# A change to a kernel

A Trainium2 kernel in raw Bass. Each change is traced through the code before it is run; then its result is given, and at the end why.

## The kernel

This version passes the check below. Parts that the changes do not touch are left out, as marked.

~~~python
from contextlib import ExitStack
import numpy as np
import concourse.bass as bass
from concourse import mybir
F32 = mybir.dt.float32
F32R = mybir.dt.float32r
BF16 = mybir.dt.bfloat16
I32 = mybir.dt.int32
ALU = mybir.AluOpType
ACT = mybir.ActivationFunctionType
AX_X = mybir.AxisListType.X
B, S, H = 16, 100, 512
N = B * S
# ... lines 14 to 48 left out
def build(nc, d, out):
# ... lines 50 to 52 left out
    def sem(name):
        n_sem[0] += 1
        stage_sems.append(nc.alloc_semaphore(name=f"{name}_{n_sem[0]}"))
        return stage_sems[-1]
# ... lines 57 to 63 left out
    with ctx:
# ... lines 65 to 73 left out
        with ExitStack() as st:
            big = sbuf(st, "big", [P, 2, IT * 2 * G], F32R)
            q_parts = big[:, 0, 0:4 * N].rearrange("p (k t b s) -> p k t b s", k=2, t=2, b=B)
            cctx = q_parts[:, :, 0, :, :].bitcast(F32)
            with ExitStack() as s1:
                q_rows = sbuf(s1, "q_rows", [P, KT, B, S])
                with ExitStack() as s2:
                    kv = sbuf(s2, "kv", [P, 2 * KT, B, S])
                    qkv_chain(nc, sem, sbuf, d, big, q_rows, kv, hT, is_v, con, wcol, flag, ps, ones)
                    end_stage()
                    self_attention(nc, sem, sbuf, d, q_rows, kv, ps, con, ident)
                    end_stage()
                dense_chain(nc, sem, sbuf, d, big, q_rows, q_parts, hT, is_v, con, wcol, flag, ps, ones)
                end_stage()
            cross_attention(nc, sem, sbuf, d, big, q_parts, cctx, ps, con, ident)
            end_stage()
            g_parts = mlp_chain(nc, sem, sbuf, d, hT, is_v, con, wcol, flag, big, ps, ones)
            end_stage()
            am = sbuf(st, "am", [P, 2, B, S])
            memory_attention(nc, sem, sbuf, d, g_parts, am, bank, con, ident)
            end_stage()
            tail_chain(nc, sem, sbuf, d, big, am, hT, con, wcol, ps, ones, out)
def wait_apart(eng, passed, sem, value):
    eng.wait_ge(sem, value)
    eng.sem_inc(passed, 1)
def qkv_chain(nc, sem, sbuf, d, big, q_rows, kv, hT, is_v, con, wcol, flag, ps, ones):
# ... lines 100 to 103 left out
    with ExitStack() as st:
# ... lines 105 to 121 left out
        for m, (h, n) in enumerate(tiles):
# ... lines 123 to 127 left out
        place = {u: (n % 8, n // 8 + 1) for n, u in enumerate(uses)}
# ... lines 129 to 137 left out
        (w_col_loaded, con_loaded, tok_loaded, pos_loaded, step, hot_ready, masks_ready, copied, w_apart, w_high, w_low, w_used, masked, high, low, squared,
         summed, inverse, angles, swapped, sined, cosed) = (
            sem(n) for n in ("w_col_loaded", "con_loaded", "tok_loaded", "pos_loaded", "step", "hot_ready", "masks_ready", "copied", "w_apart", "w_high",
                             "w_low", "w_used", "masked", "high", "low", "squared", "summed", "inverse", "angles", "swapped", "sined",
                             "cosed"))
        x_loaded = [sem("x_loaded") for _ in range(NG)]
        w_loaded = [sem("w_loaded") for _ in range(4)]
        ready, taken = [sem("ready") for _ in range(8)], [sem("taken") for _ in range(8)]
# ... lines 146 to 166 left out
        with nc.Block() as block:
# ... lines 168 to 195 left out
            def _(pe):
# ... lines 197 to 201 left out
                def product(acc, j, e, s, kt, start, stop):
                    for i, (w, part) in enumerate(((whi, 0), (wlo, 0), (whi, 1))):
# ... lines 204 to 239 left out
                for m, (h, n) in enumerate(tiles):
# ... lines 241 to 257 left out
            def _(act):
# ... lines 259 to 299 left out
                for m, (h, n) in enumerate(tiles):
# ... lines 301 to 312 left out
            def _(pool):
# ... lines 314 to 348 left out
                for m, (h, n) in enumerate(tiles):
# ... lines 350 to 366 left out
            def _(dve):
# ... lines 368 to 388 left out
                def rotate(h, n):
                    m = rotated(h, n)
                    for s in range(2):
                        b, k = place["qkv", h, n, s]
                        dve.wait_ge(ready[b], k)
                        if m:
                            b0, k0 = place["qkv", *turning_tiles[m - 1], s]
                            dve.wait_ge(taken[b0], k0)
# ... lines 397 to 431 left out
                for m, (h, n) in enumerate(tiles):
# ... lines 433 to 446 left out
def self_attention(nc, sem, sbuf, d, q_rows, kv, ps, con, ident):
    T = NH // 4
    STEPS = 2 * B
    with ExitStack() as st:
# ... lines 451 to 460 left out
        (c_loaded, c_ready, v_turned, v_ready, scored, maxed, exped, inverted, normed, turned, copied, weighted, stored) = (
            sem(x) for x in ("c_loaded", "c_ready", "v_turned", "v_ready", "scored", "maxed", "exped", "inverted", "normed", "turned",
# ... lines 463 to 536 left out
                    act.activation(v[b % 2][:, :], vb[0:S, 0:H], ACT.Copy).then_inc(v_ready, 1)
                for s in range(STEPS):
                    exponents(s)
                    if s % 2:
                        keep_v(s // 2)
            @block.gpsimd
            def _(pool):
                for s in range(STEPS):
                    pool.wait_ge(inverted, s + 1)
                    pool.tensor_tensor(probs[s % 3][:, :, :], probs[s % 3][:, :, :], rden[s % 2][:, :].unsqueeze(2).to_broadcast([S, 2 * T, S]),
                                       ALU.mult).then_inc(normed, 1)
            @block.vector
            def _(dve):
                def row_max(s):
                    dve.wait_ge(scored, s + 1)
                    if s >= 2:
                        dve.wait_ge(exped, s - 1)
                    dve.tensor_reduce(neg_max[s % 2][:, :].rearrange("p (i t) -> p i t", i=2), scores(s).rearrange("p i (t k) -> p i t k", t=T),
                                      AX_X, ALU.max, negate=True).then_inc(maxed, 1)
                def invert(s):
                    dve.wait_ge(exped, s + 1)
                    if s >= 2:
                        dve.wait_ge(normed, s - 1)
                    dve.reciprocal(rden[s % 2][:, :], den[s % 2][:, :]).then_inc(inverted, 1)
                def copy_turned(s):
                    b = s // 2
                    dve.wait_ge(turned, s + 1)
                    if b >= 2:
                        dve.wait_ge(weighted, b - 1)
                    dve.tensor_copy(probs_t[b % 2][:, s % 2], ps[0:S, 4:6, 0:T * S]).then_inc(copied, 1)
                def store(b):
                    dve.wait_ge(weighted, b + 1)
                    dve.tensor_copy(q_rows[:, :, b, :], xb[:, 0:T * S].rearrange("p (t s) -> p t s", t=T)).then_inc(stored, 1)
                dve.wait_ge(c_loaded, 16)
                dve.tensor_copy(causal[:, :], causal_f.rearrange("p j k -> p (j k)")).then_inc(c_ready, 1)
                dve.tensor_copy(ident_b[:, :], ident[0:S, 0:S]).then_inc(c_ready, 1)
                for s in range(STEPS + 4):
                    if 0 <= s - 2 < STEPS:
                        invert(s - 2)
                    if 0 <= s - 3 < STEPS:
                        copy_turned(s - 3)
                    if s < STEPS:
                        row_max(s)
                    if s >= 5 and s % 2:
                        store((s - 5) // 2)
def cross_attention(nc, sem, sbuf, d, big, q_parts, cctx, ps, con, ident):
    MP = M + 1
    NP = NH // 2
    NQ = NH // 4
    KROWS = 3 * CHD
    STACK = 2 * KROWS
    FULL = STACK + 2
    AHEAD = 3
    FIRST = -14
    with ExitStack() as st:
        def many(n, name, shape, dt=F32):
            return [sbuf(st, f"{name}{i}", shape, dt) for i in range(n)]
        qd = nc.dram_tensor("cross_q", (B, 2, 3, P, S), F32R, kind="Internal").ap()
        kd = nc.dram_tensor("cross_k", (2, 2, 3, P, MP), F32R, kind="Internal").ap()
        od = nc.dram_tensor("cross_o", (P, 2, B, S), F32, kind="Internal").ap()
        w_kv = sbuf(st, "w_kv", [P, 2, 2 * CC])
        k_raw = w_kv[:, :, 0:MP]
        w_hi = sbuf(st, "w_hi", [P, 2, 2 * CC], F32R)
        w_lo = sbuf(st, "w_lo", [P, 2, 2 * CC], F32R)
        ctx_raw = many(2, "ctx_raw", [P, 2, MP])
        ctx_hi, ctx_lo = many(3, "ctx_hi", [P, 2, MP], F32R), many(3, "ctx_lo", [P, 2, MP], F32R)
        k_hi, k_lo = many(2, "k_hi", [P, 2, MP], F32R), many(2, "k_lo", [P, 2, MP], F32R)
        ks = [big[:, 1, i * NP * MP:(i + 1) * NP * MP].rearrange("p (h m) -> p h m", h=NP) for i in range(3)]
        qs = [big[:, 0, 4 * N:4 * N + 2 * NP * S].rearrange("p (t h s) -> p t h s", t=2, h=NP), *many(2, "qs", [P, 2, NP, S], F32R)]
        vs = many(3, "vs", [MK, MT, NH, 2 * CHD])
        neg_max = many(2, "neg_max", [S, 4])
        m_parts = many(2, "m_parts", [S, 4, 32], F32R)
        probs_t = many(2, "probs_t", [MK, MT, 4 * S])
        den, got = sbuf(st, "den", [P, NQ * S]), sbuf(st, "got", [P, NQ * S])
        nrm = [t[:, :] for t in many(2, "nrm", [P, NQ * S])]
        sc, st_ps, ob, mb, xb = ps[:, 0:2, :], ps[:, 2:5, :], ps[:, 5, :], ps[:, 6, :], ps[:, 7, :]
        (w_loaded, w_high, w_ready, ctx_high, ctx_low, x_ready, k_high, k_split, x_taken, scored, maxed, m_high, m_split, max_turned,
         max_placed, shifted, exped, weighted, out_taken, den_moved, inverted, normed, q_filled, k_filled, m_cleared, ones_set, back) = (
            sem(x) for x in ("w_loaded", "w_high", "w_ready", "ctx_high", "ctx_low", "x_ready", "k_high", "k_split", "x_taken", "scored",
                             "maxed", "m_high", "m_split", "max_turned", "max_placed", "shifted", "exped", "weighted", "out_taken",
# ... lines 617 to 623 stand in the diff
                b = (n + lag) // 4
                if n % 4 == phase and 0 <= b < B:
                    out.append((b, r))
            return sorted(out, key=lambda c: c[1])
        order = [c for n in range(FIRST, 4 * B) for c in chunks(n)]
        place = {c: i for i, c in enumerate(order)}
        def natural(w, kt):
            return w[:, kt, 0:CC].rearrange("c (e p d) -> c e d p", e=2, d=CHD)
        def turned(w, kt):
            return w[:, kt, 0:CC].rearrange("c (e d p) -> c e d p", e=2, d=CHD)
        def quad(n):
            return n // NQ, n % NQ
        with nc.Block() as block:
            @block.sync
            def _(sp):
                def load_context(b):
                    if b >= 2:
                        sp.wait_ge(ctx_low, b - 1)
                    sp.dma_start(ctx_raw[b % 2][:, :, :], d["ctx_t"][b]).then_inc(ctx_loaded[b % 2], 16)
# ... lines 643 to 650 stand in the diff
                        sp.wait_ge(k_stacked[(b - 2) % 3], 16 * ((b - 2) // 3 + 1))
# ... lines 652 to 658 stand in the diff
                        sp.dma_start(qs[b % 3][e * KROWS:e * KROWS + KROWS, e, :, :].bitcast(F32),
                                     qd[b, e].rearrange("k (d p) s -> (k d) p s", d=CHD).bitcast(F32)).then_inc(q_stacked[b % 3], 16)
                def stack_keys(b):
                    sp.wait_ge(k_written[b % 2], 48 * (b // 2 + 1))
                    if b >= 3:
                        sp.wait_ge(shifted, NQ * (b - 2))
                    sp.dma_start(ks[b % 3][0:STACK, :, :].bitcast(F32),
                                 kd[b % 2].rearrange("e k (d p) c -> (e k d) p c", d=CHD).bitcast(F32)).then_inc(k_stacked[b % 3], 16)
                def write_rows(b):
                    sp.wait_ge(normed, b + 1)
                    for j in range(4):
                        pp, e = j // 2, j % 2
                        to = od[:, e, b, :].rearrange("(q pp d) s -> pp d q s", pp=2, d=CHD)[pp]
                        sp.dma_start(to, nrm[b % 2][2 * CHD * j:2 * CHD * j + CHD].rearrange("d (q s) -> d q s", q=NQ)).then_inc(o_written[b % 2], 16)
                def fetch_rows(c):
                    for r in range(2):
                        sp.wait_ge(o_written[r], 64 * (2 * c + 2))
                    sp.dma_start(cctx[:, :, 4 * c:4 * c + 4, :], od[:, :, 4 * c:4 * c + 4, :]).then_inc(back, 16)
                sp.dma_start(w_kv[:, :, :], d["w_ckv"]).then_inc(w_loaded, 16)
# ... lines 678 to 698 stand in the diff
                            fetch_rows(b // 4 - 1)
                sp.wait_ge(back, 16 * (B // 4))
            @block.gpsimd
            def _(pool):
                for tile in qs:
                    pool.memset(tile[:, :, :, :].bitcast(F32), 0.0).then_inc(q_filled, 1)
                def split_context(b):
                    pool.wait_ge(ctx_high, b + 1)
                    pool.tensor_tensor(ctx_lo[b % 3][:, :, :], ctx_raw[b % 2][:, :, :], ctx_hi[b % 3][:, :, :].bitcast(F32),
                                       ALU.subtract).then_inc(ctx_low, 1)
                def take_keys(b, r):
                    pool.wait_ge(x_taken, place[b, r] + 1)
                    if b >= 2:
                        pool.wait_ge(k_written[b % 2], 48 * (b // 2))
                    pool.tensor_copy(k_hi[b % 2][:, r, :], k_raw[:, r, :]).then_inc(k_high, 1)
                    pool.wait_ge(k_high, 2 * b + r + 1)
                    pool.tensor_tensor(k_lo[b % 2][:, r, :], k_raw[:, r, :], k_hi[b % 2][:, r, :].bitcast(F32), ALU.subtract).then_inc(k_split, 1)
                def split_max(m):
                    if m == 0:
                        pool.wait_ge(m_cleared, 2)
                    pool.wait_ge(maxed, 2 * m + 2)
                    if m >= 2:
                        pool.wait_ge(max_turned, m - 1)
                    tile = m_parts[m % 2]
                    pool.tensor_copy(tile[:, :, 0], neg_max[m % 2][:, :]).then_inc(m_high, 1)
                    pool.wait_ge(m_high, m + 1)
                    pool.tensor_tensor(tile[:, :, 1], neg_max[m % 2][:, :], tile[:, :, 0].bitcast(F32), ALU.subtract).then_inc(m_split, 1)
                split_context(0)
                for n in range(FIRST, NQ * B):
                    if 0 <= n + AHEAD - 1 < NQ * B:
                        split_max(n + AHEAD - 1)
                    for b, r in chunks(n):
                        if r < 2:
                            take_keys(b, r)
                    if n % NQ == 0 and 1 <= n // NQ + 4 < B:
                        split_context(n // NQ + 4)
            @block.tensor
            def _(pe):
                def make(c):
# ... lines 738 to 743 stand in the diff
                    for kt in range(2):
                        for n, (w, x) in enumerate(((w_hi, hi), (w_lo, hi), (w_hi, lo))):
                            start, stop = kt == 0 and n == 0, kt == 1 and n == 2
                            if r < 2:
                                ins = pe.matmul(xb[:, 0:MP], w[:, kt, r * P:r * P + P], x[:, kt, :], start=start, stop=stop)
                            else:
                                m0 = (r - 2) * (MK - 1)
                                ins = pe.matmul(xb[0:MK, 0:CC], x[:, kt, m0:m0 + MK], w[:, kt, CC:2 * CC], start=start, stop=stop)
                    ins.then_inc(x_ready, 1)
                def score(m, pp):
                    b, q = quad(m)
                    if q == 0 and pp == 0:
                        pe.wait_ge(k_stacked[b % 3], 16 * (b // 3 + 1))
                        pe.wait_ge(q_stacked[b % 3], 32 * (b // 3 + 1))
                    pair = 2 * m + pp
                    if pair:
                        pe.wait_ge(maxed, pair)
                    p = 2 * q + pp
                    for e in range(2):
                        ins = pe.matmul(sc[0:S, e, 0:MP], qs[b % 3][0:STACK, e, p, :], ks[b % 3][0:STACK, p, :], start=True, stop=True)
                    ins.then_inc(scored, 1)
                def turn_max(m):
                    pe.wait_ge(m_split, m + 1)
                    if m:
                        pe.wait_ge(max_placed, m)
                    for j in range(4):
                        ins = pe.matmul(mb[STACK:P, j * S:j * S + S], m_parts[m % 2][:, j, :].bitcast(F32), ident[0:S, 0:S], start=True, stop=True)
                    ins.then_inc(max_turned, 1)
                def shift(n):
                    b, q = quad(n)
                    if n == 0:
                        pe.wait_ge(k_filled, 3)
                    pe.wait_ge(max_placed, n + 1)
                    if n:
                        pe.wait_ge(exped, n)
                    for pp in range(2):
                        p = 2 * q + pp
                        for kt in range(MT):
                            m0 = kt * (MK - 1)
                            ins = pe.matmul(st_ps[0:MK, kt, pp * 2 * S:pp * 2 * S + 2 * S], ks[b % 3][0:FULL, p, m0:m0 + MK],
                                            qs[b % 3][0:FULL, :, p, :], start=True, stop=True)
                    ins.then_inc(shifted, 1)
                def weigh(n):
                    b, q = quad(n)
                    if q == 0:
                        pe.wait_ge(x_taken, place[b, 4] + 1)
                        if b:
                            pe.wait_ge(out_taken, b)
                    if n == 0:
                        pe.wait_ge(ones_set, 3)
                    pe.wait_ge(exped, n + 1)
                    for kt in range(MT):
                        for j in range(4):
                            h = 2 * q + j // 2 + NP * (j % 2)
                            r0 = 2 * CHD * j
# ... lines 799 to 805 stand in the diff
                        score(m, 0)
                    if 0 <= n < NQ * B:
                        shift(n)
                    for c in todo[:1]:
                        make(c)
                    if 0 <= m < NQ * B:
                        score(m, 1)
                    if 0 <= m - 1 < NQ * B:
                        turn_max(m - 1)
                    if 0 <= n - 1 < NQ * B:
                        weigh(n - 1)
                    for c in todo[1:]:
                        make(c)
            @block.scalar
            def _(act):
                def split_context(b):
                    act.wait_ge(ctx_loaded[b % 2], 16 * (b // 2 + 1))
                    if b >= 3:
                        act.wait_ge(x_ready, place[b - 3, 4] + 1)
# ... lines 825 to 830 stand in the diff
                def exp(n):
                    act.wait_ge(shifted, n + 1)
                    if n >= 2:
                        act.wait_ge(weighted, n - 1)
                    act.activation(probs_t[n % 2][:, :, :], st_ps[0:MK, :, 0:4 * S], ACT.Exp).then_inc(exped, 1)
                def place_max(m):
                    b, q = quad(m)
                    act.wait_ge(max_turned, m + 1)
                    act.activation(qs[b % 3][STACK:FULL, :, 2 * q:2 * q + 2, :].rearrange("r e p s -> r p e s"),
                                   mb[STACK:FULL, 0:4 * S].rearrange("r (p e s) -> r p e s", p=2, e=2), ACT.Copy).then_inc(max_placed, 1)
                def take_out(b):
                    act.wait_ge(weighted, NQ * (b + 1))
                    if b:
                        act.wait_ge(normed, b)
                    act.activation(got[:, :], ob[:, 0:NQ * S], ACT.Copy).then_inc(out_taken, 1)
                def take_values(b, r):
                    act.wait_ge(x_ready, place[b, r] + 1)
                    if b >= 3:
                        act.wait_ge(weighted, NQ * (b - 2))
                    act.activation(vs[b % 3][:, r - 2, :, 0:CHD], xb[0:MK, 0:CC].rearrange("p (h e) -> p h e", h=NH), ACT.Copy,
                                   scale=con[0:MK, C_ROW + r - 2:C_ROW + r - 1]).then_inc(x_taken, 1)
                act.wait_ge(w_loaded, 16)
                for kt in range(2):
                    act.activation(turned(w_hi, kt), natural(w_kv, kt), ACT.Copy).then_inc(w_high, 1)
                act.activation(w_hi[:, :, CC:2 * CC], w_kv[:, :, CC:2 * CC], ACT.Copy).then_inc(w_high, 1)
                split_context(0)
                for n in range(FIRST, NQ * B + 2):
                    if n % NQ == 1 and 0 <= n // NQ - 1 < B:
                        take_out(n // NQ - 1)
                    if 0 <= n + 1 < NQ * B:
                        place_max(n + 1)
                    if 0 <= n < NQ * B:
                        exp(n)
                    for b, r in chunks(n):
                        if r < 2:
                            take_keys(b, r)
                        else:
                            take_values(b, r)
                    if n % NQ == 0 and 1 <= n // NQ + 4 < B:
                        split_context(n // NQ + 4)
            @block.vector
            def _(dve):
                def row_max(m, pp):
                    dve.wait_ge(scored, 2 * m + pp + 1)
                    if m >= 2 and pp == 0:
                        dve.wait_ge(m_split, m - 1)
                    dve.tensor_reduce(neg_max[m % 2][:, 2 * pp:2 * pp + 2], sc[0:S, :, 0:M], AX_X, ALU.max, negate=True).then_inc(maxed, 1)
                def move_den(b):
                    dve.wait_ge(out_taken, b + 1)
                    dve.stream_shuffle(den[:, :], got[:, :], [CHD + i % CHD for i in range(32)]).then_inc(den_moved, 1)
                def invert(b):
                    dve.wait_ge(den_moved, b + 1)
                    dve.reciprocal(den[:, :], den[:, :]).then_inc(inverted, 1)
                def normalise(b):
                    dve.wait_ge(inverted, b + 1)
                    if b >= 2:
                        dve.wait_ge(o_written[b % 2], 64 * (b // 2))
                    dve.tensor_tensor(nrm[b % 2], got[:, :], den[:, :], ALU.mult).then_inc(normed, 1)
                dve.wait_ge(w_high, 3)
                for kt in range(2):
                    dve.tensor_tensor(turned(w_lo, kt), natural(w_kv, kt), turned(w_hi, kt).bitcast(F32), ALU.subtract).then_inc(w_ready, 1)
                dve.tensor_tensor(w_lo[:, :, CC:2 * CC], w_kv[:, :, CC:2 * CC], w_hi[:, :, CC:2 * CC].bitcast(F32), ALU.subtract).then_inc(w_ready, 1)
                for tile in m_parts:
                    dve.memset(tile[:, :, :].bitcast(F32), 0.0).then_inc(m_cleared, 1)
                for tile in ks:
                    dve.memset(tile[STACK:P, :, :].bitcast(F32), 1.0).then_inc(k_filled, 1)
                for tile in vs:
                    dve.tensor_copy(tile[:, :, :, CHD:2 * CHD],
                                    con[0:MK, C_ROW:C_ROW + MT].unsqueeze(2).unsqueeze(3).to_broadcast([MK, MT, NH, CHD])).then_inc(ones_set, 1)
                for n in range(FIRST, NQ * B + 3):
                    m, b = n + AHEAD, n // NQ
                    if n % NQ == 2 and 0 <= b - 1 < B:
                        normalise(b - 1)
                    if 0 <= m < NQ * B:
                        row_max(m, 0)
                    if n % NQ == 1 and 0 <= b - 1 < B:
                        move_den(b - 1)
                    if 0 <= m < NQ * B:
                        row_max(m, 1)
                    if n % NQ == 1 and 0 <= b - 1 < B:
                        invert(b - 1)
def mlp_chain(nc, sem, sbuf, d, hT, is_v, con, wcol, flag, big, ps, ones):
# ... lines 913 to 915 left out
    with ExitStack() as st:
# ... lines 917 to 919 left out
        language = sem("language")
# ... lines 921 to 936 left out
        index = {r[:4]: j for j, r in enumerate(ring)}
# ... lines 938 to 952 left out
        place = {u: (n % 8, n // 8 + 1) for n, u in enumerate(uses)}
# ... lines 954 to 969 left out
        number = {q: n for n, q in enumerate(pieces)}
        made_by = {q: sum(r[0] == "gu" for r in pieces[:n]) for n, q in enumerate(pieces)}
# ... lines 972 to 980 left out
        w_high, w_low_v, w_low_p, w_used, made, high, low_v, low_p, squared, s_added, inverse, silu_done, scaled, act_high, act_low, \
            parted, added, stored_high = (
                sem(n) for n in ("w_high", "w_low_v", "w_low_p", "w_used", "made", "high", "low_v", "low_p", "squared", "s_added",
                                 "inverse", "silu_done", "scaled", "act_high", "act_low", "parted", "added", "stored_high"))
        w_loaded = [sem("w_loaded") for _ in range(2)]
        ready, taken = [sem("ready") for _ in range(8)], [sem("taken") for _ in range(8)]
# ... lines 987 to 1018 left out
        with nc.Block() as block:
            @block.sync
            def _(sp):
                for j, r in enumerate(ring):
# ... lines 1023 to 1028 left out
            def _(pe):
# ... lines 1030 to 1037 left out
                def products(acc, j, c0, hi, lo, cols, kts, start, stop, await_pieces=None):
                    ins = None
                    for kt in kts:
# ... lines 1041 to 1043 left out
                        for n, (w, v) in enumerate(((whi, hi), (wlo, hi), (whi, lo))):
# ... lines 1045 to 1075 left out
                def down(h, i):
                    for part, kts in enumerate((range(CUT), range(CUT, IT))):
# ... lines 1078 to 1243 left out
            def _(dve):
# ... lines 1245 to 1318 left out
                def finish(k, h, i, part):
# ... lines 1320 to 1332 left out
                    for n, q in enumerate(todo):
# ... lines 1334 to 1352 left out
def dense_chain(nc, sem, sbuf, d, big, ctx, q_parts, hT, is_v, con, wcol, flag, ps, ones):
    RB = KT * P
    SCALE = 1.0 / float(np.sqrt(CHD))
    SLOTS = 8
    bank = [ps[:, i, 0:G] for i in range(8)]
    with ExitStack() as st:
# ... lines 1359 to 1367 left out
        order = {turn: n for n, turn in enumerate(turns)}
# ... lines 1369 to 1373 left out
        place = {u: (n % 8, n // 8 + 1) for n, u in enumerate(uses)}
        language, vision, queries = (0, 2, 4, 6), (1, 3, 5, 7), (8, 9)
        loads = [language[0], language[1], language[2], language[3], queries[0], queries[1], *vision]
        slot = {j: (n, 1) for n, j in enumerate(loads[:SLOTS])}
        slot.update({vision[2]: (slot[queries[0]][0], 2), vision[3]: (slot[queries[1]][0], 2)})
        split = {j: n + 1 for n, j in enumerate(loads)}
        w_high, w_low, w_apart, high_u, low_u, masked, high_c, low_c, squared, summed, inverse, q_high, q_low = (
            sem(n) for n in ("w_high", "w_low", "w_apart", "high_u", "low_u", "masked", "high_c", "low_c", "squared", "summed", "inverse",
                             "q_high", "q_low"))
        w_loaded = [sem("w_loaded") for _ in range(SLOTS)]
        ready, taken = [sem("ready") for _ in range(8)], [sem("taken") for _ in range(8)]
# ... lines 1385 to 1397 left out
        def query(g, n, part):
            return q_parts[:, n, part, :, g * GP:g * GP + GP]
# ... lines 1400 to 1404 left out
        with nc.Block() as block:
            @block.sync
            def _(sp):
                for j in loads:
                    s, m = slot[j]
# ... lines 1410 to 1413 left out
                for s in range(SLOTS):
                    sp.wait_ge(w_loaded[s], 16 * sum(slot[j][0] == s for j in loads))
            @block.tensor
            def _(pe):
# ... lines 1418 to 1423 left out
                def product(acc, j, kt, hi, lo, start, stop):
                    for i, (w, v) in enumerate(((whi, hi), (wlo, hi), (whi, lo))):
# ... lines 1426 to 1465 left out
            def _(act):
                def split_high(j):
                    s, m = slot[j]
# ... lines 1469 to 1542 left out
            def _(dve):
                def split_low(j):
                    s = slot[j][0]
# ... lines 1546 to 1551 left out
                def set_apart(n):
                    (s, m), l = slot[vision[n]], slot[language[n]][0]
# ... lines 1554 to 1619 left out
def memory_attention(nc, sem, sbuf, d, g_parts, am, bank, con, ident):
    MP = M + 1
    with ExitStack() as st:
# ... lines 1623 to 1630 left out
        loaded, mem_loaded = [sem("loaded"), sem("loaded")], [sem("mem_loaded"), sem("mem_loaded")]
        high, low, g_ready, scored, maxed, exped, turned, copied, weighted, inverted, normed, rows_turned, stored, passed = (
            sem(x) for x in ("high", "low", "g_ready", "scored", "maxed", "exped", "turned", "copied", "weighted", "inverted", "normed",
                             "rows_turned", "stored", "passed"))
        with nc.Block() as block:
# ... lines 1636 to 1671 left out
            def _(pe):
                def score(c, r):
# ... lines 1674 to 1677 left out
                    for kt in range(2):
                        for n, (part, m) in enumerate(((0, hi), (1, hi), (0, lo))):
# ... lines 1680 to 1767 left out
def tail_chain(nc, sem, sbuf, d, big, am, hT, con, wcol, ps, ones, out):
    RB = 2 * KT * P
    bank = [ps[:, i, 0:G] for i in range(8)]
    with ExitStack() as st:
# ... lines 1772 to 1779 left out
        (w_high, w_low, a_high, a_low, h_high, h_low, m_high, copied, opened, gated, fused, squared, s_added, inverse, scaled) = (
            sem(n) for n in ("w_high", "w_low", "a_high", "a_low", "h_high", "h_low", "m_high", "copied", "opened", "gated", "fused",
                             "squared", "s_added", "inverse", "scaled"))
        w_loaded = [sem("w_loaded") for _ in range(2)]
        stored = sem("stored")
        ready, taken = [sem("ready") for _ in range(8)], [sem("taken") for _ in range(8)]
# ... lines 1786 to 1793 left out
        place = {u: (n % 8, n // 8 + 1) for n, u in enumerate(uses)}
# ... lines 1795 to 1803 left out
        with nc.Block() as block:
# ... lines 1805 to 1818 left out
            def _(pe):
# ... lines 1820 to 1824 left out
                def context(g):
                    for n in range(KT):
                        acc = open_bank(("context", g, n))
                        for kt in range(2):
# ... lines 1829 to 1831 left out
                            for i, (w, part) in enumerate(((whi, 0), (wlo, 0), (whi, 1))):
# ... lines 1833 to 1838 left out
                def gates(g):
                    for n in range(KT):
# ... lines 1841 to 1843 left out
                        for kt in range(2 * KT):
# ... lines 1845 to 1851 left out
                            for i, (w, part) in enumerate(((whi, 0), (wlo, 0), (whi, 1))):
# ... lines 1853 to 2045 left out
~~~

## The check

Each version is built for the chip and then run in the instruction-level simulator with its race detector on. The run must end, and the outputs must be finite and agree with the reference within bounds. A version can fail by a data race, a semaphore race, a deadlock, NaN or inf, wrong values, a read of memory that it has not written, or a refusal by the build. The simulator fills memory that was never written with NaN and refuses most reads of bytes that still belong to an earlier tile.

## Change 1, to the kernel above

~~~diff
--- before.py
+++ after.py
@@ -617,7 +617,9 @@
                              "den_moved", "inverted", "normed", "q_filled", "k_filled", "m_cleared", "ones_set", "back"))
         ctx_loaded, k_written, o_written = ([sem(f"{x}{i}") for i in range(2)] for x in ("ctx_loaded", "k_written", "o_written"))
         k_stacked, q_stacked = ([sem(f"{x}{i}") for i in range(3)] for x in ("k_stacked", "q_stacked"))
-        q_written = [sem(f"q_written{i}") for i in range(B // 4)]
+        q_written = [sem(f"q_written{i}") for i in range(B // 4 + 1)]
+        runs = [(0, 1), (1, 4), (4, 8), (8, 12), (12, 16)]
+        run_of = {b: r for r, (b0, b1) in enumerate(runs) for b in range(b0, b1)}
         def chunks(n):
             out = []
             for r, (lag, phase) in enumerate(((14, 2), (12, 0), (7, 1), (5, 3), (5, 3))):
@@ -643,8 +645,9 @@
                 def write_queries(c):
                     for e in range(2):
                         for slot, part in enumerate((0, 0, 1)):
-                            sp.dma_start(qd[4 * c:4 * c + 4, e, slot].rearrange("b r s -> r b s").bitcast(F32),
-                                         q_parts[:, e, part, 4 * c:4 * c + 4, :].bitcast(F32)).then_inc(q_written[c], 16)
+                            b0, b1 = runs[c]
+                            sp.dma_start(qd[b0:b1, e, slot].rearrange("b r s -> r b s").bitcast(F32),
+                                         q_parts[:, e, part, b0:b1, :].bitcast(F32)).then_inc(q_written[c], 16)
                 def write_keys(b):
                     sp.wait_ge(k_split, 2 * b + 2)
                     if b >= 2:
@@ -652,7 +655,7 @@
                     for slot, tile in enumerate((k_hi, k_lo, k_hi)):
                         sp.dma_start(kd[b % 2, :, slot].rearrange("e r c -> r e c").bitcast(F32), tile[b % 2][:, :, :].bitcast(F32)).then_inc(k_written[b % 2], 16)
                 def stack_queries(b):
-                    sp.wait_ge(q_written[b // 4], 96)
+                    sp.wait_ge(q_written[run_of[b]], 96)
                     if b >= 3:
                         sp.wait_ge(shifted, NQ * (b - 2))
                     for e in range(2):
@@ -678,21 +681,24 @@
                 load_context(0)
                 load_context(1)
                 write_queries(0)
-                for b in range(3):
-                    sp.wait_ge(q_filled, b + 1)
-                    stack_queries(b)
+                sp.wait_ge(q_filled, 1)
+                stack_queries(0)
+                write_queries(1)
                 for n in range(FIRST, NQ * B + 2):
                     b, phase = n // NQ, n % NQ
+                    if phase == 2 and 0 <= b + 3 < B:
+                        write_keys(b + 3)
                     if phase == 2 and 2 <= b + 6 < B:
                         load_context(b + 6)
-                    if phase == 2 and 0 <= b + 3 < B:
-                        write_keys(b + 3)
                     if phase == 0 and 0 <= b + 2 < B:
                         stack_keys(b + 2)
+                    if phase == 0 and b in (-2, -1):
+                        sp.wait_ge(q_filled, b + 4)
+                        stack_queries(b + 3)
                     if phase == 0 and 3 <= b + 2 < B:
                         stack_queries(b + 2)
-                    if phase == 3 and b in (-3, -1, 3):
-                        write_queries({-3: 1, -1: 2, 3: 3}[b])
+                    if phase == 3 and b in (-1, 3, 7):
+                        write_queries({-1: 2, 3: 3, 7: 4}[b])
                     if phase == 1 and 0 <= b - 1 < B:
                         write_rows(b - 1)
                         if b % 4 == 0:
@@ -738,6 +744,8 @@
                     b, r = c
                     if r == 0:
                         pe.wait_ge(ctx_low, b + 1)
+                    if c == (0, 2):
+                        pe.wait_ge(w_ready, 3)
                     if place[c]:
                         pe.wait_ge(x_taken, place[c])
                     hi, lo = ctx_hi[b % 3], ctx_lo[b % 3]
@@ -799,7 +807,7 @@
                             ins = pe.matmul(ob[r0:r0 + 2 * CHD, q * S:q * S + S], vs[b % 3][:, kt, h, :],
                                             probs_t[n % 2][:, kt, j * S:j * S + S], start=kt == 0, stop=kt == MT - 1)
                     ins.then_inc(weighted, 1)
-                pe.wait_ge(w_ready, 3)
+                pe.wait_ge(w_ready, 2)
                 for n in range(FIRST, NQ * B + 1):
                     m, todo = n + AHEAD, chunks(n)
                     if 0 <= m < NQ * B:
@@ -825,6 +833,8 @@
                     act.activation(ctx_hi[b % 3][:, :, :], ctx_raw[b % 2][:, :, :], ACT.Copy).then_inc(ctx_high, 1)
                 def take_keys(b, r):
                     act.wait_ge(x_ready, place[b, r] + 1)
+                    if (b, r) == (0, 0):
+                        act.wait_ge(w_ready, 3)
                     if b >= 1:
                         act.wait_ge(k_split, 2 * b + r - 1)
                     act.activation(k_raw[:, r, :], xb[:, 0:MP], ACT.Copy).then_inc(x_taken, 1)
~~~

### Trace

**Step 1. Hunks in order.**
- Hunk 1: `q_written` grows from 4 to 5 semaphores. `runs` and `run_of` are new.
- Hunk 2: `write_queries(c)` moves batches `b0:b1` of `runs[c]` from `q_parts` to `qd`.
- Hunk 3: `stack_queries(b)` waits on `q_written[run_of[b]]`.
- Hunk 4: on SP, only queries 0 are stacked before the loop and run 1 is written there. `write_keys` moves ahead of `load_context`. Queries 1 and 2 are stacked at phase 0 of b = -2 and -1. Runs 2, 3, 4 are written at b = -1, 3, 7.
- Hunks 5 and 6: PE waits `w_ready` 2 at the start and 3 at chunk (0, 2).
- Hunk 7: ACT waits `w_ready` 3 before its first `k_raw` write.

**Step 2. Sizes.** `mb[STACK:P]` and the shuffle of 32 lanes with `CHD + i % CHD` fit CHD = 16, so KROWS = 48, STACK = 96, FULL = 98. CC = 256, NH = 16, NP = 8, NQ = 4. B = 16.

**Step 3. Do the runs cover every batch, and does each count reach 96?** The runs are 0; 1-3; 4-7; 8-11; 12-15, which is 16 batches, each once. Each call issues 2 x 3 DMAs at 16, so 96. Each run has its own semaphore, so no increment of another run can meet its wait. `b0` and `b1` are plain integers. For run 0 both sides are 128 rows x 1 x 100 and for run 1 both are 128 x 3 x 100. The partitions stay in dim 0 of `q_parts`, which is what the Trainium skill on SBUF and DMA asks of an SBUF-side pattern. The shapes agree.

**Step 4. Is each run written before SP waits on it?** SP would hang if it waited for a DMA that it issues later.
- Run 0: written, then `stack_queries(0)`.
- Run 1: before the loop; first wait in `stack_queries(1)` at n = -8.
- Run 2: n = -1 (phase 3, b = -1); `stack_queries(4)` is at b = 2, n = 8.
- Run 3: n = 15; `stack_queries(8)` at n = 24.
- Run 4: n = 31; `stack_queries(12)` at n = 40.
Every write precedes its wait.

**Step 5. Is every batch stacked once?** Batch 0 before the loop. At n = -8, b = -2 gives batch 1 with `q_filled` 2; at n = -4, b = -1 gives batch 2 with `q_filled` 3. The old branch has `3 <= b + 2`, so b = 1, n = 4 gives batch 3, and so on to b = 13 for batch 15. For b = -2 and -1 that branch is false, so nothing doubles. The pool clears qs[0], qs[1], qs[2] in that order, so counts 1, 2, 3 match the tile each DMA writes. `q_stacked[b % 3]` still gains 32 per batch.

**Step 6. `cctx` aliases part 0 of `q_parts`. Can `fetch_rows` overwrite queries not yet read out?** `fetch_rows(0)` runs at n = 17 and writes batches 0-3. Their readers are runs 0 and 1, whose 96 was awaited by SP at `stack_queries(0)` and at n = -8. `fetch_rows(1)` at n = 33 writes 4-7; run 2 was awaited at n = 8. `fetch_rows(2)` at n = 49 writes 8-11; run 3 was awaited at n = 24. `fetch_rows(3)` at n = 65 writes 12-15; run 4 was awaited at n = 40. The loop ends at n = 65 (`NQ * B + 2` exclusive), so it is reached. Run 4's read at n = 31 follows `fetch_rows(0)`, but touches batches 12-15 against 0-3. These are completion waits, not queue order, as the skill's DMA page demands.

**Step 7. Can `write_keys` ahead of `load_context` close a cycle?** First trip with both, n = -10 (b = -3): `write_keys(0)` waits `k_split` 2, from pool's `take_keys(0,0)` at -14 and `(0,1)` at -12. PE makes these at the same n from context 0; ACT takes them before its `split_context(1)`. None needs context 3. Then `load_context(3)` waits `ctx_low` 2, from pool's `split_context(1)` at -12, fed by `load_context(1)` before the loop.

n = -14 has only `load_context(2)`, on `ctx_low` 1. Its data is needed by ACT at n = -8.

n = -2 (b = -1): `write_keys(2)` waits `k_split` 6, pool at n = -4. Pool's `take_keys(2,0)` at -6 waits `k_written[0]` 48, issued by SP at -10. SP's own wait on `k_stacked[0]` 16 follows `stack_keys(0)` at -8. `load_context(5)` needs `ctx_low` 4: pool's split 3 at -4, whose load was issued at -10.

In general, at n = 4b+2, `write_keys(b+3)` needs pool chunk (b+3,1) at n = 4b and `stack_keys(b+1)` at 4(b-1). The load b+6 delayed behind it is consumed at n = 4(b+2). The dependencies run backwards in n. The last load is at b = 9 and the last key write at b = 12; no cycle appears at the end either.

**Step 8. Do the later query stacks hold PE back?** `score(4, 0)` runs at PE n = 1 and waits `q_stacked[1]` 32, issued by SP at -8. `score(8, 0)` at PE n = 5 needs the batch 2 stack from SP's n = -4. SP up to n = -4 waits on nothing later than chunk (1,1) and `ctx_low` 3. `place_max` writes rows 96-97, while the DMA writes rows 0-95, so their order does not matter. The pool clears of those rows precede its `m_split`, on which `turn_max` and then `place_max` depend.

**Step 9. Is `w_ready` 2 enough for chunks r < 2?** They read `w_hi` and `w_lo` columns `r * P:r * P + P`, 0-255. DVE's first two subtractions write `w_lo` 0-255 for kt 0 and 1. Both follow DVE's `w_high` 3, which covers all of `w_hi`. The DVE queue is strict FIFO in the skill, so count 2 means those two. Columns 256-511 are first read at r = 2.

**Step 10. Is (0, 2) the first such chunk, and does the comparison fire?** Order: n = -14 (0,0); -12 (0,1); -10 (1,0); -8 (1,1); -7 (0,2); then -6 (2,0); -5 (0,3), (0,4). `chunks` appends tuples and `make` unpacks `c`, so `c == (0, 2)` holds at n = -7. All later V chunks follow on PE. DVE reaches count 3 with no wait on PE.

**Step 11. `k_raw` lies over `w_kv`; can ACT overwrite it while DVE still reads?** `k_raw` is columns 0:MP, and MP is not printed; it might pass 256 and touch the third subtraction's source. ACT now waits `w_ready` 3 before the (0,0) copy, which covers all three DVE readers whatever MP is. Row 1 is written later on the same queue. DVE's third subtraction depends only on `w_high`, which ACT has issued before; no cycle.

**Step 12. Semaphore supply.** The stage now allocates 27 + 6 + 6 + 5 = 44. `end_stage` is left out; 44 is below the 256 on the core, of which some are reserved, and one extra is small.

**Step 13. Forecast.** No fault was found. The riskiest new access is ACT's first write of `k_raw` now that PE starts at `w_ready` 2; `act.wait_ge(w_ready, 3)` closes it. Next is the overlay of `cctx`, closed by `sp.wait_ge(q_written[run_of[b]], 96)`. The version should pass.

Verdict before the run: it passes the check (chance of passing: 94 in 100).

### Result

The version passed the check. It also gave the right result on a Trainium2 chip.

## Why change 1 passed

A near version failed with a data race:

~~~text
RaceCondition: Single-core race (core 0)
WRITE(w_kv_162) without proper synchronization with prior op READ(w_kv_162) which is DVE instruction #391, but this WRITE is only synchronized with DVE instructions through #390.
Prior Instruction I-10098 : DVE TensorTensor out=[dt.float32r@w_lo_164_set+256:[[1024, 128], [512, 2], [1, 256]]] in=[dt.float32@w_kv_162_set+256:[[1024, 128], [512, 2], [1, 256]], dt.float32@w_hi_163_set+256:[[1024, 128], [512, 2], [1, 256]]] op=AluOpType.subtract  update:S[w_ready_194]++1
[cut]
~~~

From that version to this one:

~~~diff
--- before.py
+++ after.py
@@ -834,4 +834,6 @@
                 def take_keys(b, r):
                     act.wait_ge(x_ready, place[b, r] + 1)
+                    if (b, r) == (0, 0):
+                        act.wait_ge(w_ready, 3)
                     if b >= 1:
                         act.wait_ge(k_split, 2 * b + r - 1)
~~~

`k_raw = w_kv[:, :, 0:MP]` is an overlay on the raw weights. ACT's first `take_keys` writes it while DVE may still be reading `w_kv` for `w_lo`. The old start wait `pe.wait_ge(w_ready, 3)` stood before every matmul, so `x_ready` carried all three subtractions to ACT. The change lowers it to 2, which is enough for PE's own operands in chunks with r < 2 (columns 0-255) but carries only two reads. `pe.wait_ge(w_ready, 3)` for chunk (0, 2) comes after (0, 0), so it does not guard that first write.

`act.wait_ge(w_ready, 3)` at (0, 0) restores the missing order. The near version differs only by lacking those two lines. Its message names the READ of `w_kv_162` at +256 by DVE instruction #391, the third subtraction, which increments `w_ready_194`, and says the WRITE is ordered only through #390. The writer itself is not printed; likely it is ACT's copy into `k_raw`, whose range would then reach column 256.

The rule comes from the code and the message: a write must be ordered after every reader of the bytes. The architecture page agrees that engines synchronise only through semaphores.

The five query runs hold too: each has its own semaphore, and `sp.wait_ge(q_written[run_of[b]], 96)` precedes the `fetch_rows` that reuses those rows as `cctx`.

The trace in hindsight. The forecast was right. Step 11 decided it: it found `k_raw` over `w_kv` and closed it with ACT's wait for 3. Recounts agree: 6 DMAs times 16 give 96, 27 + 6 + 6 + 5 give 44, and chunk (0, 2) falls at n = -7. Step 11 left MP open, "might pass 256"; the near run's message settles that the write meets the third subtraction's source. Step 2's CHD = 16 was inferred from unprinted constants, and step 12 rested on the left-out `end_stage`; the pass is consistent with both.

To carry over. When one engine's start wait is lowered to what its own operands need, check which other engines had received the old count through it, above all a writer of a buffer that overlays the source still being read.
